# A change to a kernel

A Trainium2 kernel in raw Bass. Each change is traced through the code before it is run; then its result is given, and at the end why.

## The inputs

From the reference program:

~~~python
kernel_name = 'mk_decoder_postln_d1_seqx_r8_f940e2'
~~~

The reference program's inputs, by name, type and shape:

~~~text
x: float32 [16, 128, 256]
fside_S2_0: float32 [128]
ctx_2048: float32 [16, 128, 256]
L0_attn_wq: float32 [256, 256]
L0_attn_wk: float32 [256, 256]
L0_attn_wv: float32 [256, 256]
L0_attn_wo: float32 [256, 256]
L0_attn_fq1_w: float32 [16, 16]
L0_attn_fq1_b: float32 [16]
L0_attn_fq2_w: float32 [16, 16]
L0_attn_fq2_b: float32 [16]
L0_attn_fk1_w: float32 [16, 16]
L0_attn_fk1_b: float32 [16]
L0_attn_fk2_w: float32 [16, 16]
L0_attn_fk2_b: float32 [16]
L0_attn_norm_w: float32 [16]
L0_xattn_k: float32 [16, 256]
L0_ffn_gate_W_packed: int32 [2048, 128]
L0_ffn_gate_scales: float32 [2048, 8]
L0_ffn_up_W_packed: int32 [2048, 128]
L0_ffn_up_scales: float32 [2048, 8]
L0_ffn_down_W_packed: int32 [256, 1024]
L0_ffn_down_scales: float32 [256, 64]
~~~

## The kernel

This version passes the check below. Parts that the changes do not touch are left out, as marked.

~~~python
import concourse.bass as bass
from concourse import mybir
from contextlib import ExitStack
F32 = mybir.dt.float32
F32R = mybir.dt.float32r
I32 = mybir.dt.int32
ALU = mybir.AluOpType
ACT = mybir.ActivationFunctionType
AX = mybir.AxisListType
P = 128
B, S, D = 16, 128, 256
H, DK = 16, 16
NB = 4
G = B // NB
T = NB * S
KT = D // P
HT = 8
CH, CI = 16, 8
F = 2048
NT = F // P
QC = 256
NQ = F // QC
NTOEP = 4
LN_EPS = 1e-5
RMS_EPS = 1e-5
STEPS = 10
def count(eng, sem, per_group, g, k):
    value = per_group * g + k
    if isinstance(value, int) and value <= 0:
        return
    eng.wait_ge(sem, value)
def nothing(*_):
    pass
def decoder_layer(nc, x, xT, ctx, ctxT, wq, wk, wvT, woT, fT, bias, skip, toep,
# ... lines 35 to 38 left out
    xT_v = xT.rearrange("(k p) t -> p k t", p=P)
    ctxT_v = ctxT.rearrange("(k p) t -> p k t", p=P)
    with ExitStack() as stack:
        def sb(name, shape, dt=F32):
            return stack.enter_context(nc.sbuf_tensor(name, shape, dt))
        def sem(name):
            return stack.enter_context(nc.semaphore(name))
# ... lines 46 to 48 left out
        wo_sb = sb("wo_sb", [P, KT, D])
# ... lines 50 to 58 left out
        b_small = sb("b_small", [P, 6])
# ... lines 60 to 62 left out
        with ExitStack() as early:
            def sbe(name, shape, dt=F32):
                return early.enter_context(nc.sbuf_tensor(name, shape, dt))
# ... lines 66 to 69 left out
        xT_lo = sb("xT_lo", [P, KT, T], F32R)
        inter_lo = sb("inter_lo", [P, 2, T], F32R)
        xT_hi = sb("xT_hi", [P, KT, T], F32R)
        x_sb = sb("x_sb", [P, NB, D])
# ... lines 74 to 84 left out
        ctx_sb = sb("ctx_sb", [P, NB, D])
# ... lines 86 to 95 left out
        psum = [stack.enter_context(nc.psum_tensor(f"bank{i}", [P, T], F32)) for i in range(8)]
# ... lines 97 to 100 left out
        def sems(*names):
            return [sem(n) for n in names]
        ld_fold, ld_wo, ld_small, ld_xT, ld_x, ld_ctxT, ld_ctx, stored = sems(
            "ld_fold", "ld_wo", "ld_small", "ld_xT", "ld_x", "ld_ctxT", "ld_ctx", "stored")
        ld_w = sems("ld_w_even", "ld_w_odd")
        ld_toep = sems(*[f"ld_toep{i}" for i in range(NTOEP)])
        fold_mm, proj_mm, v_mm, s_mm, o_mm, ms_mm, rT_mm, wo_mm, x1T_mm = sems(
            "fold_mm", "proj_mm", "v_mm", "s_mm", "o_mm", "ms_mm", "rT_mm", "wo_mm", "x1T_mm")
        y_mm, cT_mm, skip_mm, x2T_mm, gate_mm, up_mm, down_mm = sems(
            "y_mm", "cT_mm", "skip_mm", "x2T_mm", "gate_mm", "up_mm", "down_mm")
        foldhi_ready, foldlo_ready, wvhi_ready, wvlo_ready, xhi_ready, xlo_ready = sems(
            "foldhi_ready", "foldlo_ready", "wvhi_ready", "wvlo_ready", "xhi_ready", "xlo_ready")
        q2_ready, v_ready, sq_ready, wide_ready, rT_ready, x1T_ready = sems(
            "q2_ready", "v_ready", "sq_ready", "wide_ready", "rT_ready", "x1T_ready")
        x2hi_ready, gelu_ready, ihi_ready, relu_ready, whi_ready = sems(
            "x2hi_ready", "gelu_ready", "ihi_ready", "relu_ready", "whi_ready")
        dve_const, bd_ready, qk_ready, sm_ready, on_ready, z_ready, conv_ready = sems(
            "dve_const", "bd_ready", "qk_ready", "sm_ready", "on_ready", "z_ready", "conv_ready")
        ms_ready, newton_step, rms_ready, half_ready, sk_ready, x2lo_ready, inter_ready, ilo_ready = sems(
            "ms_ready", "newton_step", "rms_ready", "half_ready", "sk_ready", "x2lo_ready", "inter_ready", "ilo_ready")
# ... lines 121 to 143 left out
        raw_wk = raw_k[:].rearrange("p k (a n) -> p (k a) n", n=D)[:, 0:KT, :]
        def channels(tile, kt, h):
            return tile[:, kt, :].rearrange("p (b c) -> p b c", c=S)[:, :, h * CI:(h + 1) * CI]
        def pairs(tile, i):
            return tile[:, i, :].rearrange("p (k b j i) -> p k b j i", k=KT, b=NB, i=CI)
        units = [(m, c) for c in range(NQ) for m in range(3)]
        NU = 2 * len(units)
# ... lines 151 to 154 left out
        for n in range(4):
            slots[n] = scores[4 * n:4 * n + 4]
        pause = ("pause", 0)
        slots[4] = [scores[16], ("squares", 0), ("squares", 1)]
        slots[5] = [("sums", 0), ("sums", 1), ("rms", 0)]
        slots[6] = [pause, pause, ("wide", 0)]
        slots[7] = [("factor", 0), pause, pause]
        slots[8] = [("outproj", 0), ("outproj", 1), pause]
        slots[9] = [("norm", 0), pause, ("x1T", 0)]
        slots[10] = [pause, pause, conv[0]]
        for n in range(5):
            slots[11 + n] = conv[3 * n + 1:3 * n + 4]
        def with_piece(name, k):
            return name in ("rms", "factor", "norm") or name == "score" and k % 2 == 1
        SECOND = [(1, 1, 1), (1, 1, 1), (1, 0, 1), (1, 0, 1), (1, 0, 1), (1, 0, 0), (0, 1, 1), (1, 1, 1), (1, 0, 1),
                  (1, 0, 0), (0, 1, 1), (1, 0, 1), (1, 0, 1), (1, 1, 1), (1, 0, 1), (1, 0, 1)]
        START = 3
        FIRST = START + 4 + sum(with_piece(*stage) for slot in slots for stage in slot)
        UNITS_FIRST = FIRST // 2 + 2
        def schedule(eng, turn, front, gate, up, down, unpack):
            pieces = iter(range(NU + 4))
            def beside(times=1):
                for _ in range(times):
                    for n in pieces:
                        unpack(n)
                        break
            def run(g, stages):
                for name, k in stages:
                    if name in front:
                        front[name](g, k)
            def slot(prev, g, s, times=(0, 0, 0)):
                each = -(-len(slots[s]) // 3)
                for i, part in enumerate((gate, up, down)):
                    beside(times[i])
                    part(prev, s)
                    if g is not None:
                        run(g, slots[s][i * each:(i + 1) * each])
            beside(START)
            turn(None, None, 0, lambda pair: beside(1))
            for s in range(NT):
                for stage in slots[s]:
                    run(0, [stage])
                    if with_piece(*stage):
                        beside()
            turn(None, 0, 1, lambda pair: beside(pair // 2))
            for s in range(NT):
                slot(0, 1, s, SECOND[s])
            with eng.Fori(2, G) as g:
                turn(g - 2, g - 1, g)
                for s in range(NT):
                    slot(g - 1, g, s)
            turn(G - 2, G - 1, None)
            for s in range(NT):
                slot(G - 1, None, s)
            turn(G - 1, None, None)
        def spread_waits(eng, g, u):
            mt, hc, b = u // 8, u // 4 % 2, u % 4
            count(eng, qk_ready, 4, g, 2 * mt + 1)
            if u >= 4:
                count(eng, s_mm, 16, g, u - 3)
            elif u < 2:
                count(eng, y_mm, 16, g, 0)
                count(eng, conv_ready, 16, g, 0)
            return mt, hc, b
        block = stack.enter_context(nc.Block())
        @block.sync
        def _(sp):
            def load(g):
                tok, seq = (g * T, g * NB) if isinstance(g, int) else (sp.snap(g * T), sp.snap(g * NB))
                count(sp, v_mm, 2, g, 0)
                sp.dma_start(xT_sb[:], xT_v[:, :, bass.ds(tok, T)]).then_inc(ld_xT, 16)
                if isinstance(g, int):
                    sp.wait_ge(*((z_ready, 16 * g) if g else (fold_mm, 4)))
                else:
                    count(sp, stored, 16, g, -16)
                sp.dma_start(ctxT_sb[:], ctxT_v[:, :, bass.ds(tok, T)]).then_inc(ld_ctxT, 16)
                count(sp, x2_ready, NB, g, 0)
                sp.dma_start(x_sb[:], x_v[:, bass.ds(seq, NB), :]).then_inc(ld_x, 16)
                sp.dma_start(ctx_sb[:], ctx_v[:, bass.ds(seq, NB), :]).then_inc(ld_ctx, 16)
            sp.dma_start(raw_wq, wq.rearrange("(k p) n -> p k n", p=P)).then_inc(ld_fold, 16)
            sp.dma_start(raw_wk, wk.rearrange("(k p) n -> p k n", p=P)).then_inc(ld_fold, 16)
            def fetch(u):
                m, c = units[u]
                codes, scales = packed[m]
                sp.dma_start(raw_w[:, u % 2, :], codes[:, c * QC:(c + 1) * QC]).then_inc(ld_w[u % 2], 16)
                src = scales[:, c * QC:(c + 1) * QC].unsqueeze(1).broadcast_to([HT, P // HT, QC])
                sp.dma_start(raw_s[:, u % 2, :], src).then_inc(ld_w[u % 2], 16)
            fetch(0)
            fetch(1)
            load(0)
            for u in range(2, len(units)):
                if u == UNITS_FIRST:
                    load(1)
                sp.wait_ge(scale_ready, 2 * u - 2)
                fetch(u)
            with sp.Fori(2, G) as g:
                load(g)
            sp.wait_ge(stored, 16 * G)
        @block.gpsimd
        def _(pool):
# ... lines 255 to 263 left out
            masks = ((head_one, HT, DK), (skip_mat, CH, CI))
            for tile, n, w in masks:
                nc.gpsimd.affine_select(out=tile[:], in_=tile[:], compare_op=ALU.is_ge, fill=0.0, base=0,
                                        pattern=[[-w, n], [0, w]], channel_multiplier=1).then_inc(pool_mask, 1)
            pool.wait_ge(pool_mask, 2)
            for tile, n, w in masks:
                nc.gpsimd.affine_select(out=tile[:], in_=tile[:], compare_op=ALU.is_ge, fill=0.0, base=w - 1,
                                        pattern=[[w, n], [0, w]], channel_multiplier=-1).then_inc(const_ready, 1)
            nc.gpsimd.affine_select(out=ident[:], in_=ident[:], compare_op=ALU.not_equal, fill=1.0,
                                    base=0, pattern=[[-1, P]], channel_multiplier=1).then_inc(const_ready, 1)
            nc.gpsimd.affine_select(out=causal[:], in_=causal[:], compare_op=ALU.is_ge, fill=0.0,
                                    base=0, pattern=[[1, P]], channel_multiplier=-1).then_inc(const_ready, 1)
            pool.wait_ge(dve_const, 7)
            def unpack(step):
                n = step - 2
                if n < 0 or n >= NU:
                    return
                pool.wait_ge(relu_ready, 2 * n + 2)
                pool.wait_ge(sum4_ready, n + 1)
                nc.gpsimd.tensor_tensor(relu6[:, n % 2], relu4[:, n % 2], relu6[:, n % 2], ALU.subtract)\
                    .then_inc(sum6_ready, 1)
                pool.wait_ge(sum6_ready, n + 1)
                pool.wait_ge(scale_ready, n + 1)
                if n >= 2:
                    pool.wait_ge(whi_ready, n - 1)
                    pool.wait_ge(wlo_ready, n - 1)
                nc.gpsimd.tensor_tensor(weight[:, n % 2], relu6[:, n % 2], sgn_scale[:, n % 3], ALU.mult)\
                    .then_inc(deq_ready, 1)
            def rstd(g, ln):
                count(pool, ve_ready[ln], 2, g, 2)
                nc.gpsimd.tensor_tensor(ve[:, ln, :], ve[:, ln, :], minus_half[:].broadcast_to([P, NB]),
                                        ALU.pow).then_inc(rstd_ready[ln], 1)
            def spread(g, u):
                mt, hc, b = spread_waits(pool, g, u)
                nc.gpsimd.tensor_tensor(qbd[:, u % 4, :].rearrange("p (h c) -> p h c", c=S),
                                        qT_sb[:, mt, b * S:(b + 1) * S].unsqueeze(1).broadcast_to([P, 4, S]),
                                        head_sel[:, 4 * hc:4 * hc + 4].unsqueeze(2).broadcast_to([P, 4, S]),
                                        ALU.mult).then_inc(spread_ready[1], 1)
            def score(g, u):
                if u + 2 < 16 and u % 2:
                    spread(g, u + 2)
            def norm(g, _):
                rstd(g, 0)
            def x1T(g, _):
                products(g, 0)
            def skip_products(g):
                count(pool, x1_ready, NB, g, NB)
                count(pool, ld_ctx, 16, g, 16)
                count(pool, s_mm, 16, g, 16)
                nc.gpsimd.tensor_tensor(prod_sb[:].rearrange("p k t -> p (k t)"),
                                        x_sb[:].rearrange("p b f -> p (b f)"),
                                        ctx_sb[:].rearrange("p b f -> p (b f)"), ALU.mult).then_inc(prod_ready, 1)
            def conv(g, h):
                if h < CH - 1:
                    products(g, h + 1)
                if h == CH - 2:
                    skip_products(g)
            def products(g, h):
                if h == 0:
                    count(pool, ld_ctxT, 16, g, 16)
                    count(pool, s_mm, 16, g, 16)
                if h >= 2:
                    count(pool, y_mm, 16, g, h - 1)
                for kt in range(KT):
                    if h == 0:
                        count(pool, x1T_ready, 2, g, kt + 1)
                    v_i = channels(x1T_sb, kt, h).unsqueeze(2).broadcast_to([P, NB, CI, CI])
                    c_j = channels(ctxT_sb, kt, h).unsqueeze(3).broadcast_to([P, NB, CI, CI])
                    nc.gpsimd.tensor_tensor(pairs(kv_sb, h % 2)[:, kt], v_i, c_j, ALU.mult).then_inc(kv_ready, 1)
            def turn(done, prev, g, beside=nothing):
                if prev is not None:
                    rstd(prev, 1)
                if g is not None:
                    for pair in range(4):
                        beside(pair)
                    spread(g, 1)
                if done is not None:
                    rstd(done, 2)
                    at = done * NB if isinstance(done, int) else pool.snap(done * NB)
                    count(pool, res_ready, NB, done, NB)
                    pool.dma_start(out_v[:, bass.ds(at, NB), :], res_sb).then_inc(stored, 16)
            schedule(pool, turn, {"score": score, "norm": norm, "x1T": x1T, "conv": conv}, nothing, nothing, nothing, unpack)
        @block.scalar
        def _(act):
            act.dma_start(f_small[:], fT.rearrange("n p e -> p n e")).then_inc(ld_small, 16)
            act.dma_start(b_small[:, 0:5], bias).then_inc(ld_small, 16)
            act.dma_start(skip_sb[:], skip).then_inc(ld_small, 16)
            act.dma_start(wv_sb[:], wvT.rearrange("(k p) n -> p k n", p=P)).then_inc(ld_wo, 16)
            act.dma_start(wo_sb[:], woT.rearrange("(k p) n -> p k n", p=P)).then_inc(ld_wo, 16)
            for i in range(4):
                act.wait_ge(fold_mm, i + 1)
                nc.scalar.activation(fold_hi[:, i].rearrange("p k n -> p (k n)"), fb[i][:, :], ACT.Copy)\
                    .then_inc(foldhi_ready, 1)
            act.wait_ge(ld_wo, 32)
            nc.scalar.activation(wv_hi[:], wv_sb[:], ACT.Copy).then_inc(wvhi_ready, 1)
            act.wait_ge(filled, 8)
            act.wait_ge(bd_ready, 1)
            def unpack(step):
                if 1 <= step <= NU:
                    n = step - 1
                    act.wait_ge(code_ready, n + 1)
                    if n >= 2:
                        act.wait_ge(sum6_ready, n - 1)
                    nc.scalar.activation(relu4[:, n % 2], code[:, n % 3], ACT.Relu, bias=act_bias[:, 0:1],
                                         scale=0.125)\
                        .then_inc(relu_ready, 1)
# ... lines 370 to 373 left out
                if 3 <= step <= NU + 2:
                    q = step - 3
                    act.wait_ge(deq_ready, q + 1)
                    (m, c), w = units[q // 2], q % 2
                    nc.scalar.activation(ffn_hi[:, m, w, c * QC:(c + 1) * QC], weight[:, q % 2], ACT.Copy)\
                        .then_inc(whi_ready, 1)
            def proj(g, p):
                is_q = p % 4 == 0
                count(act, proj_mm, 8, g, p + 1)
                count(act, qk_ready, 4, g, p // 2 - 1)
                if p < 4:
                    count(act, cT_mm, 2, g, 0)
                nc.scalar.activation(gate_q[:, (p // 2) % 2, :], fb[0][:, :], ACT.Identity,
                                     scale=DK ** -0.5 if is_q else 1.0,
                                     bias=b_small[:, 5:6] if is_q else b_small[:, 3:4]).then_inc(q2_ready, 1)
            def vproj(g, j):
                count(act, v_mm, 2, g, j + 1)
                count(act, o_mm, 16, g, 0)
                nc.scalar.activation(
                    v_sb[:, 2 * j:2 * j + 2].rearrange("p b t (w e) -> p (b t) w e", e=DK)[:, :, 0:3:2, :],
                    fb[2 + j][:, :].rearrange("p (n w e) -> p n w e", w=2, e=DK), ACT.Copy).then_inc(v_ready, 1)
            def spread(g, u):
                mt, hc, b = spread_waits(act, g, u)
                for k in range(4):
                    h = 4 * hc + k
                    last = nc.scalar.activation(qbd[:, u % 4, k * P:(k + 1) * P], qT_sb[:, mt, b * S:(b + 1) * S],
                                                ACT.Copy, scale=head_sel[:, h:h + 1])
                last.then_inc(spread_ready[0], 1)
            def score(g, u):
                if u + 2 < 16 and u % 2 == 0:
                    spread(g, u + 2)
            def squares(g, mt):
                count(act, o_mm, 16, g, 8 * mt + 8)
                count(act, spread_ready[0], 8, g, 4 * mt + 4)
                count(act, spread_ready[1], 8, g, 4 * mt + 4)
                nc.scalar.activation(rms_sb[:, mt, :], fb[2 + mt][:, :], ACT.Square).then_inc(sq_ready, 1)
            def wide(g, _):
                count(act, ms_mm, 2, g, 2)
                count(act, rms_ready, 1, g, 1)
                nc.scalar.activation(rms_sb[:].rearrange("p k (n e) -> p (k n) e", e=DK),
                                     inv_rms[:].unsqueeze(2).broadcast_to([P, NB * H, DK]), ACT.Copy)\
                    .then_inc(wide_ready, 1)
            def factor(g, _):
                for mt in range(KT):
                    count(act, rT_mm, 2, g, mt + 1)
                    nc.scalar.activation(fac_sb[:, mt, :], fb[mt][:, :], ACT.Copy).then_inc(rT_ready, 1)
            def x1T(g, _):
                for j in range(KT):
                    count(act, x1T_mm, 2, g, j + 1)
                    nc.scalar.activation(x1T_sb[:, j, :], fb[2 + j][:, :], ACT.Copy).then_inc(x1T_ready, 1)
            def load_filter(g, h):
                if h < NTOEP - 1:
                    count(act, y_mm, 16, g, 0)
                else:
                    count(act, y_mm, 16, g, h - NTOEP + 1)
                act.dma_start(toep_sb[:, h % NTOEP, :], toep[h]).then_inc(ld_toep[h % NTOEP], 16)
            def conv(g, h):
                if h + NTOEP - 1 < CH:
                    load_filter(g, h + NTOEP - 1)
            def norm(g, _):
                for h in range(NTOEP - 1):
                    load_filter(g, h)
            def turn(done, prev, g, beside=nothing):
                if g is not None:
                    for kt in range(KT):
                        count(act, ld_xT, 16, g, 16)
                        nc.scalar.activation(xT_hi[:, kt, :], xT_sb[:, kt, :], ACT.Copy)\
                            .then_inc(xhi_ready, 1)
                    for p in range(0, 8, 2):
                        proj(g, p)
                        beside(p // 2)
                    spread(g, 0)
                    vproj(g, 0)
                if prev is not None:
                    for w in range(2):
                        count(act, x2T_mm, 2, prev, w + 1)
                        nc.scalar.activation(x2T_hi[:, w, :], x2T_ps[w][:, :], ACT.Copy).then_inc(x2hi_ready, 1)
                if g is not None:
                    vproj(g, 1)
            def gelu(g, n):
                count(act, gate_mm, NT, g, n + 1)
                if n >= 2:
                    count(act, down_mm, NT, g, n - 1)
                nc.scalar.activation(inter[:, n % 2, :], gate_ps[:, :], ACT.Gelu_apprx_tanh).then_inc(gelu_ready, 1)
            def inner_hi(g, n):
                count(act, inter_ready, NT, g, n + 1)
                if n >= 2:
                    count(act, down_mm, NT, g, n - 1)
                nc.scalar.activation(inter_hi[:, n % 2, :], inter[:, n % 2, :], ACT.Copy).then_inc(ihi_ready, 1)
            schedule(act, turn, {"score": score, "squares": squares, "wide": wide, "factor": factor, "x1T": x1T,
                                 "norm": norm, "conv": conv},
                     gelu, inner_hi, nothing, unpack)
        @block.vector
        def _(dve):
            dve.wait_ge(ld_small, 48)
            dve.wait_ge(const_ready, 4)
            for i in range(4):
                nc.vector.tensor_tensor(f_bd[:, i, :].rearrange("p (h e) -> p h e", e=DK), head_one[:],
                                        f_small[:, i, :].unsqueeze(1).broadcast_to([P, HT, DK]), ALU.mult)\
                    .then_inc(dve_const, 1)
            nc.vector.tensor_copy(head_sel[:], head_one[:, :, 0]).then_inc(dve_const, 1)
            nc.vector.tensor_scalar(skip_mat[:], skip_mat[:], skip_sb[:, 0:1], None, ALU.mult).then_inc(dve_const, 1)
            nc.vector.tensor_scalar(b_small[:, 5:6], b_small[:, 1:2], DK ** -0.5, None, ALU.mult).then_inc(bd_ready, 1)
            for i in range(4):
                dve.wait_ge(foldhi_ready, i + 1)
                nc.vector.tensor_tensor(fold_lo[:, i].rearrange("p k n -> p (k n)"), fb[i][:, :],
                                        fold_hi[:, i].rearrange("p k n -> p (k n)").bitcast(F32), ALU.subtract)\
                    .then_inc(foldlo_ready, 1)
            dve.wait_ge(ld_wo, 32)
            nc.vector.tensor_scalar(wo_sb[:], wo_sb[:], b_small[:, 4:5], None, ALU.mult).then_inc(dve_const, 1)
            dve.wait_ge(wvhi_ready, 1)
            nc.vector.tensor_tensor(wv_lo[:], wv_sb[:], wv_hi[:].bitcast(F32), ALU.subtract)\
                .then_inc(wvlo_ready, 1)
            dve.wait_ge(dve_const, 7)
            def unpack(n):
                if 2 <= n <= NU + 1:
                    q = n - 2
                    dve.wait_ge(relu_ready, 2 * q + 1)
                    nc.vector.scalar_tensor_tensor(relu4[:, q % 2], code[:, q % 3], -0.125, relu4[:, q % 2],
                                                   ALU.mult, ALU.subtract).then_inc(sum4_ready, 1)
                if n >= 4:
                    q = n - 4
                    (m, c), w = units[q // 2], q % 2
                    dve.wait_ge(whi_ready, q + 1)
                    nc.vector.tensor_tensor(ffn_lo[:, m, w, c * QC:(c + 1) * QC], weight[:, q % 2],
                                            ffn_hi[:, m, w, c * QC:(c + 1) * QC].bitcast(F32), ALU.subtract)\
                        .then_inc(wlo_ready, 1)
                if n < NU:
# ... lines 502 to 511 left out
                    nc.vector.scalar_tensor_tensor(sgn_scale[:, n % 3], sgn_scale[:, n % 3].bitcast(I32), 4.0, raw_s[:, u % 2],
                                                   ALU.subtract, ALU.mult).then_inc(scale_ready, 1)
            def proj(g, p):
                mt, is_q = p // 4, p % 4 == 1
                count(dve, proj_mm, 8, g, p + 1)
                count(dve, q2_ready, 4, g, p // 2 + 1)
                if is_q:
                    count(dve, on_ready, 2, g, 0)
                else:
                    count(dve, skip_mm, 2, g, 0)
                nc.vector.scalar_tensor_tensor((qT_sb if is_q else kT_sb)[:, mt, :], fb[1][:, :],
                                               b_small[:, 0:1] if is_q else b_small[:, 2:3],
                                               gate_q[:, (p // 2) % 2, :], ALU.add, ALU.mult).then_inc(qk_ready, 1)
            def score(g, u):
                if u == 16:
                    return
                count(dve, s_mm, 16, g, u + 1)
                count(dve, o_mm, 16, g, u - 1)
                nc.vector.tensor_tensor(sc_sb[:, u % 2], fb[u % 2][:, :].rearrange("p (h c) -> p h c", c=P),
                                        causal[:].unsqueeze(1).broadcast_to([P, 4, P]), ALU.mult).then_inc(sm_ready, 1)
            def rms(g, _):
                count(dve, ms_mm, 2, g, 2)
                if not isinstance(g, int) or g:
                    count(dve, wide_ready, 1, g, 0)
                nc.vector.tensor_scalar(mean_sq[:], fb[0][:, 0:NB * H], 1.0 / DK, RMS_EPS, ALU.mult, ALU.add)\
                    .then_inc(ms_ready, 1)
                count(dve, ms_ready, 1, g, 1)
# ... lines 539 to 541 left out
                nc.vector.tensor_scalar(inv_rms[:].bitcast(I32), newton[:].bitcast(I32), -1, 0x5f3759df,
                                        ALU.mult, ALU.add).then_inc(newton_step, 1)
                for i in range(3):
                    count(dve, newton_step, STEPS, g, 3 * i + 2)
                    nc.vector.tensor_tensor(newton[:], inv_rms[:], inv_rms[:], ALU.mult).then_inc(newton_step, 1)
                    count(dve, newton_step, STEPS, g, 3 * i + 3)
                    nc.vector.scalar_tensor_tensor(newton[:], newton[:], -0.5, mean_sq[:], ALU.mult, ALU.mult)\
                        .then_inc(newton_step, 1)
                    count(dve, newton_step, STEPS, g, 3 * i + 4)
                    nc.vector.scalar_tensor_tensor(inv_rms[:], newton[:], 1.5, inv_rms[:], ALU.add, ALU.mult)\
                        .then_inc(rms_ready if i == 2 else newton_step, 1)
            def factor(g, _):
                count(dve, o_mm, 16, g, 16)
                for mt in range(KT):
                    count(dve, rT_ready, 2, g, mt + 1)
                    nc.vector.tensor_tensor(o_sb[:, mt, :], fb[2 + mt][:, :], fac_sb[:, mt, :], ALU.mult)\
                        .then_inc(on_ready, 1)
            def stats(g, ln, tile, j):
                for b in (2 * j, 2 * j + 1):
                    if b == 2:
                        count(dve, st_ready[ln], NB, g, 2)
                    nc.vector.bn_stats(st[:, ln, b, :], tile[:, b, :]).then_inc(st_ready[ln], 1)
                if j == 0:
                    return
                for b in (0, 1):
                    nc.vector.bn_aggr(mv[:, ln, b, :], st[:, ln, b, :]).then_inc(mv_ready[ln], 1)
                count(dve, st_ready[ln], NB, g, 4)
                count(dve, mv_ready[ln], NB, g, 2)
                nc.vector.tensor_scalar(ve[:, ln, 0:2], mv[:, ln, 0:2, 1], LN_EPS, None, ALU.add).then_inc(ve_ready[ln], 1)
                for b in (2, 3):
                    nc.vector.bn_aggr(mv[:, ln, b, :], st[:, ln, b, :]).then_inc(mv_ready[ln], 1)
            def normalise(g, ln, tile, into):
                count(dve, mv_ready[ln], NB, g, NB)
                nc.vector.tensor_scalar(ve[:, ln, 2:4], mv[:, ln, 2:4, 1], LN_EPS, None, ALU.add).then_inc(ve_ready[ln], 1)
                count(dve, rstd_ready[ln], 1, g, 1)
                for b in range(NB):
                    nc.vector.tensor_scalar(into[:, b, :], tile[:, b, :], mv[:, ln, b, 0:1], ve[:, ln, b:b + 1],
                                            ALU.subtract, ALU.mult).then_inc(ln_ready[ln], 1)
            def outproj(g, j):
                count(dve, wo_mm, 2, g, j + 1)
                count(dve, ld_x, 16, g, 16)
                both = x_sb[:, 2 * j:2 * j + 2].rearrange("p b f -> p (b f)")
                nc.vector.tensor_tensor(both, fb[j][:, :], both, ALU.add).then_inc(y_ready[0], 1)
                count(dve, y_ready[0], 2, g, j + 1)
                stats(g, 0, x_sb, j)
            def norm(g, _):
                normalise(g, 0, x_sb, x_sb)
            def conv(g, h):
                if h:
                    conv_sum(g, h - 1)
            def conv_sum(g, h):
                count(dve, y_mm, 16, g, h + 1)
                count(dve, ld_ctxT, 16, g, 16)
                if h >= 2:
                    count(dve, conv_ready, 16, g, h - 1)
                for lt in range(KT):
                    c_i = channels(ctxT_sb, lt, h).unsqueeze(2).broadcast_to([P, NB, CI, CI])
                    last = nc.vector.tensor_tensor(pairs(z_sb, h % 2)[:, lt],
                                                   fb[h % 2][:, :].rearrange("p (k b j i) -> p k b j i", k=KT, b=NB, i=CI)[:, lt],
                                                   c_i, ALU.mult)
                last.then_inc(z_ready, 1)
                count(dve, z_ready, 16, g, h + 1)
                nc.vector.tensor_reduce(conv_sb[:, :, :, h * CI:(h + 1) * CI], pairs(z_sb, h % 2), AX.X, ALU.add)\
                    .then_inc(conv_ready, 1)
            def x2_half(g, j):
                both = x_sb[:, 2 * j:2 * j + 2].rearrange("p b f -> p (b f)")
                ctx2 = ctx_sb[:, 2 * j:2 * j + 2].rearrange("p b f -> p (b f)")
                count(dve, skip_mm, 2, g, j + 1)
                nc.vector.tensor_tensor(ctx2, skip_ps[j][:, :], ctx2, ALU.mult).then_inc(sk_ready, 1)
                count(dve, cT_mm, 2, g, j + 1)
                nc.vector.tensor_tensor(both, fb[2 + j][:, :], both, ALU.add).then_inc(half_ready, 1)
                count(dve, half_ready, 2, g, j + 1)
                count(dve, sk_ready, 2, g, j + 1)
                nc.vector.tensor_tensor(both, both, ctx2, ALU.add).then_inc(y_ready[1], 1)
                count(dve, y_ready[1], 2, g, j + 1)
                stats(g, 1, x_sb, j)
            def total(done, prev):
                if prev is None:
                    dve.wait_ge(stored, 16 * done)
                count(dve, down_mm, NT, done, NT)
                for j in range(2):
                    nc.vector.tensor_tensor(res_sb[:, 2 * j:2 * j + 2].rearrange("p b f -> p (b f)"), down_ps[j][:, :],
                                            x2_sb[:, 2 * j:2 * j + 2].rearrange("p b f -> p (b f)"), ALU.add)\
                        .then_inc(y_ready[2], 1)
            def turn(done, prev, g, beside=nothing):
                if prev is not None:
                    conv_sum(prev, CH - 1)
                if g is not None:
                    for kt in range(KT):
                        count(dve, xhi_ready, 2, g, kt + 1)
                        nc.vector.tensor_tensor(xT_lo[:, kt, :], xT_sb[:, kt, :],
                                                xT_hi[:, kt, :].bitcast(F32), ALU.subtract).then_inc(xlo_ready, 1)
                if done is not None:
                    total(done, prev)
                if prev is not None:
                    x2_half(prev, 0)
                if g is not None:
                    proj(g, 1)
                    beside(0)
                if prev is not None:
                    x2_half(prev, 1)
                if g is not None:
                    proj(g, 3)
                    beside(1)
                if prev is not None:
                    if done is not None:
                        count(dve, y_ready[2], 2, done, 2)
                    normalise(prev, 1, x_sb, x2_sb)
                if g is not None:
                    proj(g, 5)
                    beside(2)
                    proj(g, 7)
                    beside(3)
                if done is not None:
                    count(dve, y_ready[2], 2, done, 2)
                    stats(done, 2, res_sb, 0)
                    stats(done, 2, res_sb, 1)
                if prev is not None:
                    for w in range(2):
                        count(dve, x2hi_ready, 2, prev, w + 1)
                        nc.vector.tensor_tensor(x2T_lo[:, w, :], x2T_ps[w][:, :], x2T_hi[:, w, :].bitcast(F32),
                                                ALU.subtract).then_inc(x2lo_ready, 1)
                if done is not None:
                    normalise(done, 2, res_sb, res_sb)
            def split(g, n):
                count(dve, ihi_ready, NT, g, n + 1)
                if n >= 2:
                    count(dve, down_mm, NT, g, n - 1)
                nc.vector.tensor_tensor(inter_lo[:, n % 2, :], inter[:, n % 2, :], inter_hi[:, n % 2, :].bitcast(F32),
                                        ALU.subtract).then_inc(ilo_ready, 1)
            def inner(g, n):
                count(dve, up_mm, NT, g, n + 1)
                count(dve, gelu_ready, NT, g, n + 1)
                nc.vector.tensor_tensor(inter[:, n % 2, :], up_ps[:, :], inter[:, n % 2, :], ALU.mult).then_inc(inter_ready, 1)
            schedule(dve, turn, {"score": score, "rms": rms, "factor": factor, "outproj": outproj, "norm": norm,
                                 "conv": conv}, nothing, inner, split, unpack)
        @block.tensor
        def _(pe):
            pe.wait_ge(ld_fold, 32)
            pe.wait_ge(dve_const, 4)
            for i in range(4):
                raw = raw_wq if i < 2 else raw_wk
                for kt in range(KT):
                    for mt in range(KT):
                        at = kt * D + mt * P
                        last = nc.tensor.matmul(fb[i][:, at:at + P], raw[:, mt, kt * P:(kt + 1) * P], f_bd[:, i, :],
                                                start=True, stop=True)
                last.then_inc(fold_mm, 1)
            pe.wait_ge(ld_wo, 32)
            pe.wait_ge(dve_const, 7)
            def split_mm(ps, w_hi, w_lo, x_hi, x_lo, start, stop):
                nc.tensor.matmul(ps, w_hi, x_lo, start=start, stop=False, skip_group_check=True)
                nc.tensor.matmul(ps, w_lo, x_hi, start=False, stop=False, skip_group_check=True)
                return nc.tensor.matmul(ps, w_hi, x_hi, start=False, stop=stop, skip_group_check=True)
            def proj(g, p):
                mt, is_k, first = p // 4, p % 4 // 2, p % 2
                if p == 0:
                    count(pe, z_ready, 16, g, 0)
                if isinstance(g, int) and g == 0:
                    pe.wait_ge(foldlo_ready, 2 if p < 2 else 4)
                if first:
                    count(pe, qk_ready, 4, g, p // 2)
                else:
                    count(pe, q2_ready, 4, g, p // 2)
                i = 2 * is_k + (0 if first else 1)
                cols = slice(mt * P, (mt + 1) * P)
                for kt in range(KT):
                    if p == 0:
                        count(pe, xlo_ready, 2, g, kt + 1)
                    last = split_mm(fb[first][:, :], fold_hi[:, i, kt, cols], fold_lo[:, i, kt, cols],
                                    xT_hi[:, kt, :], xT_lo[:, kt, :], kt == 0, kt == KT - 1)
                last.then_inc(proj_mm, 1)
            def vproj(g, j):
                if j == 0:
                    count(pe, half_ready, 2, g, 0)
                    if isinstance(g, int) and g == 0:
                        pe.wait_ge(wvlo_ready, 1)
                for b in (2 * j, 2 * j + 1):
                    for kt in range(KT):
                        toks = slice(b * S, (b + 1) * S)
                        last = split_mm(fb[2 + j][:, (b % 2) * D:(b % 2 + 1) * D], xT_hi[:, kt, toks],
                                        xT_lo[:, kt, toks], wv_hi[:, kt, :], wv_lo[:, kt, :],
                                        kt == 0, kt == KT - 1)
                last.then_inc(v_mm, 1)
            def score(g, u):
                if u < 16:
# ... lines 728 to 748 left out
            def sums(g, mt):
                count(pe, sm_ready, 16, g, 16)
                count(pe, sq_ready, 2, g, mt + 1)
                for b in range(NB):
                    at = b * H + mt * HT
                    last = nc.tensor.matmul(fb[0][:, at:at + HT], rms_sb[:, mt, b * S:(b + 1) * S], head_sel[:],
                                            start=True, stop=True)
                last.then_inc(ms_mm, 1)
            def factor(g, _):
                count(pe, wide_ready, 1, g, 1)
                wide = rms_sb[:].rearrange("p k t -> p (k t)")
                for mt in range(KT):
                    for b in range(NB):
                        at = b * D + mt * P
                        last = nc.tensor.transpose(fb[mt][:, b * S:(b + 1) * S], wide[:, at:at + P], ident[:])
                    last.then_inc(rT_mm, 1)
            def outproj(g, j):
                count(pe, on_ready, 2, g, 2)
                for b in (2 * j, 2 * j + 1):
                    for kt in range(KT):
                        last = nc.tensor.matmul(fb[j][:, (b % 2) * D:(b % 2 + 1) * D],
                                                o_sb[:, kt, b * S:(b + 1) * S], wo_sb[:, kt, :],
                                                start=kt == 0, stop=kt == KT - 1)
                last.then_inc(wo_mm, 1)
            def x1T(g, _):
                for b in range(NB):
                    count(pe, x1_ready, NB, g, b + 1)
                    for j in range(KT):
                        last = nc.tensor.transpose(fb[2 + j][:, b * S:(b + 1) * S], x_sb[:, b, j * P:(j + 1) * P],
                                                   ident[:])
                        if b == NB - 1:
                            last.then_inc(x1T_mm, 1)
            def conv(g, h):
                count(pe, ld_toep[h % NTOEP], 16 * CH // NTOEP, g, 16 * (h // NTOEP + 1))
                count(pe, kv_ready, 32, g, 2 * h + 1)
                if h >= 2:
                    count(pe, z_ready, 16, g, h - 1)
                n = NB * CI * CI
                diag, off = toep_sb[:, h % NTOEP, 0:P], toep_sb[:, h % NTOEP, P:2 * P]
                kv = kv_sb[:, h % 2, :]
                nc.tensor.matmul(fb[h % 2][:, 0:n], diag, kv[:, 0:n], start=True, stop=True)
                nc.tensor.matmul(fb[h % 2][:, n:2 * n], off, kv[:, 0:n], start=True, stop=False)
                count(pe, kv_ready, 32, g, 2 * h + 2)
                nc.tensor.matmul(fb[h % 2][:, n:2 * n], diag, kv[:, n:2 * n], start=False, stop=True).then_inc(y_mm, 1)
            def conv_out(g):
                count(pe, prod_ready, 1, g, 1)
                for j in range(2):
                    nc.tensor.matmul(skip_ps[j][:, :], skip_mat[:].rearrange("p h i -> p (h i)"), prod_sb[:, j, :],
                                     start=True, stop=True).then_inc(skip_mm, 1)
                count(pe, conv_ready, 16, g, 16)
                for j in range(2):
                    for b in (2 * j, 2 * j + 1):
                        for lt in range(KT):
                            at = (b % 2) * D + lt * P
                            last = nc.tensor.transpose(fb[2 + j][:, at:at + P], conv_sb[:, lt, b, :], ident[:])
                    last.then_inc(cT_mm, 1)
            def x2T(g):
                count(pe, sk_ready, 2, g, 2)
                for b in range(NB):
                    count(pe, x2_ready, NB, g, b + 1)
                    for w in range(2):
                        last = nc.tensor.transpose(x2T_ps[w][:, b * S:(b + 1) * S], x2_sb[:, b, w::2], ident[:])
                        if b == NB - 1:
                            last.then_inc(x2T_mm, 1)
            def turn(done, prev, g, beside=nothing):
                if done is not None:
                    down(done, NT - 1)
                if prev is not None:
                    conv_out(prev)
                if g is not None:
                    for p in range(8):
                        proj(g, p)
                    vproj(g, 0)
                if prev is not None:
                    x2T(prev)
                if g is not None:
                    vproj(g, 1)
            def weights_ready(g, n, m):
                if isinstance(g, int) and g == 0 and n % 2 == 0:
                    pe.wait_ge(wlo_ready, 2 * (3 * (n // 2) + m))
            def down(g, n):
                weights_ready(g, n, 3)
                count(pe, ihi_ready, NT, g, n + 1)
                count(pe, ilo_ready, NT, g, n + 1)
                cols = slice(n // 2 * D, (n // 2 + 1) * D)
                for b in range(NB):
                    toks = slice(b * S, (b + 1) * S)
                    last = split_mm(down_ps[b // 2][:, (b % 2) * D:(b % 2 + 1) * D],
                                    inter_hi[:, n % 2, toks], inter_lo[:, n % 2, toks],
                                    ffn_hi[:, 2, n % 2, cols], ffn_lo[:, 2, n % 2, cols],
                                    n == 0 and b % 2 == 0, n == NT - 1)
                last.then_inc(down_mm, 1)
            def times_x2(g, n, m, ps, free, done):
                weights_ready(g, n, m + 1)
                if n:
                    count(pe, free, NT, g, n)
                cols = slice(n * P, (n + 1) * P)
                for w in range(2):
                    if n == 0 and m == 0:
                        count(pe, x2hi_ready, 2, g, w + 1)
                        count(pe, x2lo_ready, 2, g, w + 1)
                    last = split_mm(ps[:, :], ffn_hi[:, m, w, cols], ffn_lo[:, m, w, cols],
                                    x2T_hi[:, w, :], x2T_lo[:, w, :], w == 0, w == 1)
                last.then_inc(done, 1)
            def gate(g, n):
                times_x2(g, n, 0, gate_ps, gelu_ready, gate_mm)
            def up(g, n):
                times_x2(g, n, 1, up_ps, inter_ready, up_mm)
            def down_before(g, n):
                if n:
                    down(g, n - 1)
            schedule(pe, turn, {"score": score, "sums": sums, "factor": factor, "outproj": outproj, "x1T": x1T,
                                "conv": conv}, gate, up, down_before, nothing)
def kernel(**inputs):
# ... lines 863 to 870 left out
    def by_input(packed):
        t = packed.reshape(NT // 2, P, 2, -1).transpose(3, 0, 2, 1)
        return t.reshape(t.shape[0], -1)
    def down_rows(packed):
        t = packed.T.reshape(NT // 2, -1, D).transpose(1, 0, 2)
        return t.reshape(t.shape[0], -1)
    arrays = {
# ... lines 878 to 885 left out
        "fT": np.stack([np.tile(a[f"attn_{n}_w"].T, (heads, 1)) for n in ("fq1", "fq2", "fk1", "fk2")]),
        "bias": np.stack([np.tile(a[n], heads) for n in ("attn_fq1_b", "attn_fq2_b", "attn_fk1_b", "attn_fk2_b",
# ... lines 888 to 899 left out
    aps = {n: nc.dram_tensor(f"in_{n}", v.shape, mybir.dt.from_np(v.dtype), kind="ExternalInput").ap()
           for n, v in arrays.items()}
    out = nc.dram_tensor("out_0", (B, S, D), F32, kind="ExternalOutput").ap()
# ... lines 903 to 906 left out
~~~

## The check

Each version is built for the chip and then run in the instruction-level simulator with its race detector on. The run must end, and the outputs must be finite and agree with the reference within bounds. A version can fail by a data race, a semaphore race, a deadlock, NaN or inf, wrong values, a read of memory that it has not written, or a refusal by the build. The simulator fills memory that was never written with NaN and refuses most reads of bytes that still belong to an earlier tile.

## Change 1, to the kernel above

~~~diff
--- before.py
+++ after.py
@@ -167,8 +167,8 @@
         def with_piece(name, k):
             return name in ("rms", "factor", "norm") or name == "score" and k % 2 == 1
         SECOND = [(1, 1, 1), (1, 1, 1), (1, 0, 1), (1, 0, 1), (1, 0, 1), (1, 0, 0), (0, 1, 1), (1, 1, 1), (1, 0, 1),
-                  (1, 0, 0), (0, 1, 1), (1, 0, 1), (1, 0, 1), (1, 1, 1), (1, 0, 1), (1, 0, 1)]
-        START = 3
+                  (1, 0, 1), (0, 1, 1), (1, 1, 1), (1, 0, 1), (1, 1, 1), (1, 0, 1), (1, 0, 1)]
+        START = 1
         FIRST = START + 4 + sum(with_piece(*stage) for slot in slots for stage in slot)
         UNITS_FIRST = FIRST // 2 + 2
         def schedule(eng, turn, front, gate, up, down, unpack):
@@ -219,10 +219,13 @@
         block = stack.enter_context(nc.Block())
         @block.sync
         def _(sp):
+            def load_xT(g, tok):
+                count(sp, v_mm, 2, g, 0)
+                sp.dma_start(xT_sb[:], xT_v[:, :, bass.ds(tok, T)]).then_inc(ld_xT, 16)
             def load(g):
                 tok, seq = (g * T, g * NB) if isinstance(g, int) else (sp.snap(g * T), sp.snap(g * NB))
-                count(sp, v_mm, 2, g, 0)
-                sp.dma_start(xT_sb[:], xT_v[:, :, bass.ds(tok, T)]).then_inc(ld_xT, 16)
+                if not isinstance(g, int) or g:
+                    load_xT(g, tok)
                 if isinstance(g, int):
                     sp.wait_ge(*((z_ready, 16 * g) if g else (fold_mm, 4)))
                 else:
@@ -233,6 +236,7 @@
                 sp.dma_start(ctx_sb[:], ctx_v[:, bass.ds(seq, NB), :]).then_inc(ld_ctx, 16)
             sp.dma_start(raw_wq, wq.rearrange("(k p) n -> p k n", p=P)).then_inc(ld_fold, 16)
             sp.dma_start(raw_wk, wk.rearrange("(k p) n -> p k n", p=P)).then_inc(ld_fold, 16)
+            load_xT(0, 0)
             def fetch(u):
                 m, c = units[u]
                 codes, scales = packed[m]
@@ -345,12 +349,19 @@
             schedule(pool, turn, {"score": score, "norm": norm, "x1T": x1T, "conv": conv}, nothing, nothing, nothing, unpack)
         @block.scalar
         def _(act):
+            def split_x(g):
+                for kt in range(KT):
+                    count(act, ld_xT, 16, g, 16)
+                    nc.scalar.activation(xT_hi[:, kt, :], xT_sb[:, kt, :], ACT.Copy)\
+                        .then_inc(xhi_ready, 1)
             act.dma_start(f_small[:], fT.rearrange("n p e -> p n e")).then_inc(ld_small, 16)
             act.dma_start(b_small[:, 0:5], bias).then_inc(ld_small, 16)
             act.dma_start(skip_sb[:], skip).then_inc(ld_small, 16)
             act.dma_start(wv_sb[:], wvT.rearrange("(k p) n -> p k n", p=P)).then_inc(ld_wo, 16)
             act.dma_start(wo_sb[:], woT.rearrange("(k p) n -> p k n", p=P)).then_inc(ld_wo, 16)
             for i in range(4):
+                if i == 2:
+                    split_x(0)
                 act.wait_ge(fold_mm, i + 1)
                 nc.scalar.activation(fold_hi[:, i].rearrange("p k n -> p (k n)"), fb[i][:, :], ACT.Copy)\
                     .then_inc(foldhi_ready, 1)
@@ -435,10 +446,8 @@
                     load_filter(g, h)
             def turn(done, prev, g, beside=nothing):
                 if g is not None:
-                    for kt in range(KT):
-                        count(act, ld_xT, 16, g, 16)
-                        nc.scalar.activation(xT_hi[:, kt, :], xT_sb[:, kt, :], ACT.Copy)\
-                            .then_inc(xhi_ready, 1)
+                    if not isinstance(g, int) or g:
+                        split_x(g)
                     for p in range(0, 8, 2):
                         proj(g, p)
                         beside(p // 2)
@@ -465,6 +474,11 @@
                      gelu, inner_hi, nothing, unpack)
         @block.vector
         def _(dve):
+            def split_x(g):
+                for kt in range(KT):
+                    count(dve, xhi_ready, 2, g, kt + 1)
+                    nc.vector.tensor_tensor(xT_lo[:, kt, :], xT_sb[:, kt, :],
+                                            xT_hi[:, kt, :].bitcast(F32), ALU.subtract).then_inc(xlo_ready, 1)
             dve.wait_ge(ld_small, 48)
             dve.wait_ge(const_ready, 4)
             for i in range(4):
@@ -474,13 +488,15 @@
             nc.vector.tensor_copy(head_sel[:], head_one[:, :, 0]).then_inc(dve_const, 1)
             nc.vector.tensor_scalar(skip_mat[:], skip_mat[:], skip_sb[:, 0:1], None, ALU.mult).then_inc(dve_const, 1)
             nc.vector.tensor_scalar(b_small[:, 5:6], b_small[:, 1:2], DK ** -0.5, None, ALU.mult).then_inc(bd_ready, 1)
+            dve.wait_ge(ld_wo, 32)
+            nc.vector.tensor_scalar(wo_sb[:], wo_sb[:], b_small[:, 4:5], None, ALU.mult).then_inc(dve_const, 1)
             for i in range(4):
+                if i == 2:
+                    split_x(0)
                 dve.wait_ge(foldhi_ready, i + 1)
                 nc.vector.tensor_tensor(fold_lo[:, i].rearrange("p k n -> p (k n)"), fb[i][:, :],
                                         fold_hi[:, i].rearrange("p k n -> p (k n)").bitcast(F32), ALU.subtract)\
                     .then_inc(foldlo_ready, 1)
-            dve.wait_ge(ld_wo, 32)
-            nc.vector.tensor_scalar(wo_sb[:], wo_sb[:], b_small[:, 4:5], None, ALU.mult).then_inc(dve_const, 1)
             dve.wait_ge(wvhi_ready, 1)
             nc.vector.tensor_tensor(wv_lo[:], wv_sb[:], wv_hi[:].bitcast(F32), ALU.subtract)\
                 .then_inc(wvlo_ready, 1)
@@ -570,9 +586,9 @@
                 nc.vector.tensor_scalar(ve[:, ln, 0:2], mv[:, ln, 0:2, 1], LN_EPS, None, ALU.add).then_inc(ve_ready[ln], 1)
                 for b in (2, 3):
                     nc.vector.bn_aggr(mv[:, ln, b, :], st[:, ln, b, :]).then_inc(mv_ready[ln], 1)
-            def normalise(g, ln, tile, into):
                 count(dve, mv_ready[ln], NB, g, NB)
                 nc.vector.tensor_scalar(ve[:, ln, 2:4], mv[:, ln, 2:4, 1], LN_EPS, None, ALU.add).then_inc(ve_ready[ln], 1)
+            def normalise(g, ln, tile, into):
                 count(dve, rstd_ready[ln], 1, g, 1)
                 for b in range(NB):
                     nc.vector.tensor_scalar(into[:, b, :], tile[:, b, :], mv[:, ln, b, 0:1], ve[:, ln, b:b + 1],
@@ -610,6 +626,9 @@
                 nc.vector.tensor_tensor(ctx2, skip_ps[j][:, :], ctx2, ALU.mult).then_inc(sk_ready, 1)
                 count(dve, cT_mm, 2, g, j + 1)
                 nc.vector.tensor_tensor(both, fb[2 + j][:, :], both, ALU.add).then_inc(half_ready, 1)
+            def x2_rest(g, j):
+                both = x_sb[:, 2 * j:2 * j + 2].rearrange("p b f -> p (b f)")
+                ctx2 = ctx_sb[:, 2 * j:2 * j + 2].rearrange("p b f -> p (b f)")
                 count(dve, half_ready, 2, g, j + 1)
                 count(dve, sk_ready, 2, g, j + 1)
                 nc.vector.tensor_tensor(both, both, ctx2, ALU.add).then_inc(y_ready[1], 1)
@@ -627,14 +646,13 @@
                 if prev is not None:
                     conv_sum(prev, CH - 1)
                 if g is not None:
-                    for kt in range(KT):
-                        count(dve, xhi_ready, 2, g, kt + 1)
-                        nc.vector.tensor_tensor(xT_lo[:, kt, :], xT_sb[:, kt, :],
-                                                xT_hi[:, kt, :].bitcast(F32), ALU.subtract).then_inc(xlo_ready, 1)
+                    if not isinstance(g, int) or g:
+                        split_x(g)
                 if done is not None:
                     total(done, prev)
                 if prev is not None:
                     x2_half(prev, 0)
+                    x2_rest(prev, 0)
                 if g is not None:
                     proj(g, 1)
                     beside(0)
@@ -644,12 +662,15 @@
                     proj(g, 3)
                     beside(1)
                 if prev is not None:
+                    x2_rest(prev, 1)
+                if g is not None:
+                    proj(g, 5)
+                    beside(2)
+                if prev is not None:
                     if done is not None:
                         count(dve, y_ready[2], 2, done, 2)
                     normalise(prev, 1, x_sb, x2_sb)
                 if g is not None:
-                    proj(g, 5)
-                    beside(2)
                     proj(g, 7)
                     beside(3)
                 if done is not None:
~~~

### Trace

1. The hunks, in diff order.
- `SECOND`: slot 9 becomes (1,0,1), slot 11 becomes (1,1,1). `START` goes from 3 to 1, so `FIRST` and `UNITS_FIRST` change.
- SP: `load_xT` is split out, and group 0's xT DMA is issued before `fetch(0)`.
- ACT: `split_x(0)` writes `xT_hi` inside the fold loop at `i == 2`; the turn skips it for integer 0.
- DVE: `split_x(0)` writes `xT_lo` at `i == 2`; the `wo_sb` scaling moves before the fold loop.
- DVE: the second `ve` write moves from `normalise` into `stats`.
- DVE: `x2_half` is cut into `x2_half` and `x2_rest`, and the turn is reordered around proj 3, 5 and 7.

2. Piece totals. `NQ` = 8, so there are 24 units, `NU` = 48 and 52 pieces. With-piece stages are 8 odd scores plus rms, factor and norm, 11 in all. `FIRST` was 18 and is 16. The second turn gives 0+0+1+1 = 2. `SECOND` summed to 34 and now sums to 36. Both totals are 54, enough for 52; the iterator simply runs dry.

3. Can PE wait on `wlo_ready` for a piece that DVE emits only behind `inner`? For even s, `up` needs 2*(3*s/2+2) = 3s+4 increments, thus 3s+8 DVE pieces. Before `inner(s)` DVE has 18 plus earlier slots plus the first two entries:
- s=0: 20 against 8.
- s=6: 32 against 26.
- s=10: 41 against 38.
- s=12: 46 against 44.
- s=14: 51 against 50.
The last fits by one. `down(14)` in slot 15 needs 52 and has all. In the printed waits of `unpack`, Pool needs DVE's steps up to the same one, and every other wait needs only earlier steps of the others. This closes as far as the printed part of `unpack` shows.

4. SP. `UNITS_FIRST` is 16//2+2 = 10. `fetch(9)` waits `scale_ready` 16, which DVE step 15 supplies before the second turn. `load(1)` then blocks on `z_ready` 16 and `x2_ready` 4, set within that turn. DVE now runs step 16 (`beside(2)`) before `normalise(prev, 1)`; it uses unit 8, already fetched. Step 17 also uses unit 8. No cycle arises.

5. Early xT load. `load_xT(0, 0)` has no wait because `count` returns at 0. The old code also issued it before the `fold_mm` wait, so it gains no new predecessor requirement from the printed code. ACT waits `ld_xT` 16, and the DMA is now queued before any blocking SP wait. `xhi_ready` and `xlo_ready` still get two increments per group.

6. `wo_sb` scaling earlier. It waits `ld_wo` 32, whose two DMAs ACT issues before its loop. It reads `b_small[:, 4:5]`, covered by `ld_small` 48. `dve_const` still totals 4+1+1+1 = 7. PE may now pass `dve_const` 7 sooner, but `proj(0, 0)` waits `foldlo_ready` 2 before writing banks 0 and 1, `p = 2` waits 4, and `vproj` waits `wvlo_ready` 1. Banks 0 to 3 are therefore protected.

7. The moved `ve` write. `stats(j=1)` now waits `mv_ready` NB, writes `ve[:, ln, 2:4]` and makes the second `ve_ready` increment. Pool's `rstd` waits 2 per group, and `normalise` still waits `rstd_ready`. The previous group's `normalise` precedes this write on DVE. Closed.

8. The second turn on DVE: half 0, rest 0, proj 1, half 1, proj 3, rest 1, proj 5, normalise, proj 7. Pool sits in `rstd(prev, 1)` until rest 1, but proj 1 and 3 need only PE and ACT, and the turn has no piece before rest 1. PE reaches `vproj(g, 0)` with `half_ready` 2 set by half 1, then `x2T` waits `x2_ready`. proj 7 does not wait on `x2T`. `x2_rest` keeps `half_ready`, `sk_ready` and `y_ready[1]`. The `done` wait before writing `x2_sb` is retained. Closed.

9. Which bytes does the early `xT_lo` write hit? Allocation reads `with ExitStack() as early:` with `sbe` entering tensors in `early`; the context ends, and of the printed lines next come `xT_lo = sb(...)`, `inter_lo`, then `xT_hi`. If no left-out line allocates before it, the freed addresses are thus offered first to `xT_lo`, 2*512*4 = 4096 bytes per partition, then to `inter_lo`. The names inside `early` are in the omitted lines. Names read only in setup include `f_small` (4*16*4 = 256 bytes if packed), `f_bd` (2048), `skip_sb` and `wv_sb` (2048), whose readers all lie before the main schedule.

10. Who still reads such bytes at `i == 2`? `f_bd` is the moving operand of `nc.tensor.matmul(..., f_bd[:, i, :], ...)` for i = 2 and 3. ACT's split stands before its wait for `fold_mm` 3, DVE's before its wait for `foldhi_ready` 3; neither proves those folds finished. `wv_sb` is worse: ACT reads it for `wv_hi` after its loop, and DVE reads it for `wv_lo` later still. The write of `xT_lo` goes ahead of both.

11. Did the old order protect this? DVE wrote `xT_lo` only in `turn`, after `wv_lo` on the same engine, which itself waits `wvhi_ready` 1, and after all four `foldhi_ready` waits. Of those waits, the move abandons `wvhi_ready` 1 and `foldhi_ready` 3 and 4. `xT_hi`, written by ACT without a wait on `wvlo_ready`, lies behind two DVE-written buffers, which fits a layout relying on DVE's old order. The new `xT_lo` write has only `xhi_ready`, which ACT raises before reading `wv_sb`. PE's remaining fold reads have no wait either. The exact overlap cannot be confirmed from the printed lines.

12. Weighing. Schedule counts, SP order, layer-norm split and turn reorder close. The open place is `split_x(0)` on DVE writing `xT_lo` over memory released by `early` while setup readers remain. PE and ACT are other engines, so unordered access would be reported as a race first, ahead of wrong V weights. The forecast is a data race, with uncertainty because the early allocations are unprinted.

Verdict before the run: it fails with a data race (chance of passing: 40 in 100).

### Result

The version passed the check.

## Why change 1 passed

A near version deadlocked:

~~~text
DeadlockException: Deadlock detected!
simulate(): machine quiescent with 6 timeline(s) still parked — deadlock:
  Core 0: PE waits for DVE, DVE waits for PE.
  The program has branches, so an instruction said to be still to come may never run.
  Core 0: PE is stuck at I-5061 (EventSemaphore, just before kernel.py:707): wlo_ready (Sem166) is 45 and must be >= 46. DVE I-3095 (TensorTensor, kernel.py:514) would add 1, but comes 7 instructions after I-3083, where DVE is stuck; 2 more instructions would add to it.
[cut]
~~~

From that version to this one:

~~~diff
--- before.py
+++ after.py
@@ -168,5 +168,5 @@
             return name in ("rms", "factor", "norm") or name == "score" and k % 2 == 1
         SECOND = [(1, 1, 1), (1, 1, 1), (1, 0, 1), (1, 0, 1), (1, 0, 1), (1, 0, 0), (0, 1, 1), (1, 1, 1), (1, 0, 1),
-                  (1, 0, 0), (0, 1, 1), (1, 0, 1), (1, 0, 1), (1, 1, 1), (1, 0, 1), (1, 0, 1)]
+                  (1, 0, 1), (0, 1, 1), (1, 1, 1), (1, 0, 1), (1, 1, 1), (1, 0, 1), (1, 0, 1)]
         START = 1
         FIRST = START + 4 + sum(with_piece(*stage) for slot in slots for stage in slot)
@@ -587,7 +587,7 @@
                 for b in (2, 3):
                     nc.vector.bn_aggr(mv[:, ln, b, :], st[:, ln, b, :]).then_inc(mv_ready[ln], 1)
-            def normalise(g, ln, tile, into):
                 count(dve, mv_ready[ln], NB, g, NB)
                 nc.vector.tensor_scalar(ve[:, ln, 2:4], mv[:, ln, 2:4, 1], LN_EPS, None, ALU.add).then_inc(ve_ready[ln], 1)
+            def normalise(g, ln, tile, into):
                 count(dve, rstd_ready[ln], 1, g, 1)
                 for b in range(NB):
@@ -627,4 +627,7 @@
                 count(dve, cT_mm, 2, g, j + 1)
                 nc.vector.tensor_tensor(both, fb[2 + j][:, :], both, ALU.add).then_inc(half_ready, 1)
+            def x2_rest(g, j):
+                both = x_sb[:, 2 * j:2 * j + 2].rearrange("p b f -> p (b f)")
+                ctx2 = ctx_sb[:, 2 * j:2 * j + 2].rearrange("p b f -> p (b f)")
                 count(dve, half_ready, 2, g, j + 1)
                 count(dve, sk_ready, 2, g, j + 1)
@@ -650,4 +653,5 @@
                 if prev is not None:
                     x2_half(prev, 0)
+                    x2_rest(prev, 0)
                 if g is not None:
                     proj(g, 1)
@@ -659,10 +663,13 @@
                     beside(1)
                 if prev is not None:
+                    x2_rest(prev, 1)
+                if g is not None:
+                    proj(g, 5)
+                    beside(2)
+                if prev is not None:
                     if done is not None:
                         count(dve, y_ready[2], 2, done, 2)
                     normalise(prev, 1, x_sb, x2_sb)
                 if g is not None:
-                    proj(g, 5)
-                    beside(2)
                     proj(g, 7)
                     beside(3)
~~~

The tightest place is `up(14)` in the second pass. `weights_ready` asks `wlo_ready` for 2*(3*7+2) = 46. Increment k comes from piece index k+3, so DVE must have emitted 50 pieces before it blocks in `inner(14)`, which waits for that same `up` through `up_mm`.

Here DVE has `FIRST` = 1+4+11 = 16 pieces, 2 in the second turn, 32 in slots 0 to 13 and 1 at the head of slot 14. That is 51, one spare. The lines that secure it are the `SECOND` entries (1, 0, 1) at slot 9 and (1, 1, 1) at slot 11.

The near version had (1, 0, 0) and (1, 0, 1) there: 16+2+30+1 = 49 pieces, thus `wlo_ready` 45. The message prints exactly this: 45, "must be >= 46", with the adding DVE TensorTensor "7 instructions after" the place where DVE is stuck. The next piece stands behind `inner(14)`, so PE and DVE wait for each other. The three pieces left match the one named plus "2 more".

The starting kernel also had 51, with `START = 3`; lowering it to 1 took two away, and the new entries return two. The rule comes from the code's `weights_ready`, `unpack` and `slot`; the message confirms the count.

On a chip. No chip run of this version is shown, and a pass in the simulator leaves that open.

The trace in hindsight. Steps 9 to 12 went wrong. Step 9's "freed addresses are thus offered first to `xT_lo`" was joined in step 10 to `f_bd` and `wv_sb` as if either belonged to `early`; no printed line says so. Step 11 admits that the overlap is unconfirmed, yet step 12 makes it the verdict.

The run with its race detector found no such conflict. Printed code gave an alternative: `f_small` is read by DVE earlier in its own stream than `split_x(0)`, and DVE's `foldhi_ready` 1 wait covers those reads through PE's wait for `dve_const` 4, so a setup-only tensor does exist whose reuse there would not put a later reader on another engine. That `xT_hi` stands behind two other buffers says nothing about which tensors were freed.

Step 3 was right, and its recount holds: 20, 32, 41, 46 and 51 pieces against 8, 26, 38, 44 and 50. It left out s = 2, 4 and 8, whose margins are larger than at s = 14. The closures in steps 4 to 8 agree with the run.

To carry over. When a change moves work pieces between an early phase and a per-slot table, count at each slot the pieces the producer emits before it blocks on the consumer, against the consumer's wait value. A suspected overlap of buffers needs a printed line that places both.
